# A change to a kernel

A Trainium2 kernel in raw Bass. Each change is traced through the code before it is run; then its result is given, and at the end why.

## The inputs

From the reference program:

~~~python
kernel_name = 'mk_decoder_preln_d4_seqx_r8_9e159d'
~~~

The reference program's inputs, by name, type and shape:

~~~text
x: float32 [8, 256, 128]
ctx_1024: float32 [8, 64, 128]
mask_1xSxS2_if1: int32 [1, 256, 64]
L0_attn_Wq: float32 [128, 128]
L0_attn_Wk: float32 [128, 128]
L0_attn_Wv: float32 [128, 128]
L0_attn_Wo: float32 [128, 128]
L0_attn_norm_w: float32 [16]
L0_xattn_Wq: float32 [128, 128]
L0_xattn_bq: float32 [128]
L0_xattn_Wk: float32 [128, 128]
L0_xattn_bk: float32 [128]
L0_xattn_Wv: float32 [128, 128]
L0_xattn_bv: float32 [128]
L0_xattn_Wo: float32 [128, 128]
L0_xattn_bo: float32 [128]
L0_ffn_weight: float32 [128, 128]
L0_ffn_bias: float32 [128]
L1_attn_W_kv: float32 [128, 32]
L1_attn_g_kv: float32 [32]
L1_attn_W_kdec: float32 [32, 128]
L1_attn_W_vdec: float32 [32, 128]
L1_attn_W_q: float32 [128, 64]
L1_attn_W_qdec: float32 [64, 128]
L1_attn_W_krope: float32 [128, 512]
L1_attn_W_qrope: float32 [64, 512]
L1_attn_W_o: float32 [128, 128]
L1_ffn_centroids: float32 [16, 128]
L1_ffn_expert_biases: float32 [16]
L1_ffn_Wr: float32 [16, 128, 128]
L1_ffn_br: float32 [16, 128]
L1_ffn_Ws: float32 [2, 128, 128]
L1_ffn_bs: float32 [2, 128]
L2_attn_q_proj_weight: float32 [128, 128]
L2_attn_k_proj_weight: float32 [128, 128]
L2_attn_v_proj_weight: float32 [128, 128]
L2_attn_o_proj_weight: float32 [128, 128]
L2_xattn_Wq: float32 [128, 128]
L2_xattn_bq: float32 [128]
L2_xattn_Wk: float32 [128, 128]
L2_xattn_bk: float32 [128]
L2_xattn_Wv: float32 [128, 128]
L2_xattn_bv: float32 [128]
L2_xattn_Wo: float32 [128, 128]
L2_xattn_bo: float32 [128]
L2_ffn_router_w: float32 [64, 128]
L2_ffn_e_bias: float32 [64]
L2_ffn_gate_w: float32 [64, 128, 64]
L2_ffn_up_w: float32 [64, 128, 64]
L2_ffn_down_w: float32 [64, 64, 128]
L2_ffn_sh_gate_w: float32 [128, 256]
L2_ffn_sh_up_w: float32 [128, 256]
L2_ffn_sh_down_w: float32 [256, 128]
L3_attn_wq: float32 [128, 128]
L3_attn_wk: float32 [128, 128]
L3_attn_wv: float32 [128, 128]
L3_attn_wo: float32 [128, 128]
L3_attn_norm1_w: float32 [128]
L3_attn_norm2_w: float32 [128]
L3_attn_w1: float32 [512, 128]
L3_attn_w2: float32 [128, 512]
L3_attn_w3: float32 [512, 128]
L3_xattn_Wq: float32 [128, 128]
L3_xattn_bq: float32 [128]
L3_xattn_Aq: float32 [16, 128]
L3_xattn_Bq: float32 [128, 16]
L3_xattn_Wf: float32 [256, 128]
L3_xattn_bf: float32 [256]
L3_xattn_Af: float32 [16, 128]
L3_xattn_Bf: float32 [256, 16]
L3_xattn_Wp: float32 [128, 128]
L3_xattn_bp: float32 [128]
L3_xattn_Ap: float32 [16, 128]
L3_xattn_Bp: float32 [128, 16]
L3_ffn_Wr: float32 [8, 128]
L3_ffn_W1: float32 [8, 512, 128]
L3_ffn_b1: float32 [8, 512]
L3_ffn_W2: float32 [8, 128, 512]
L3_ffn_b2: float32 [8, 128]
~~~

## The kernel

This version passes the check below. Parts that the changes do not touch are left out, as marked.

~~~python
from contextlib import ExitStack, contextmanager
import numpy as np
import concourse.bass as bass
from concourse import mybir
F32 = mybir.dt.float32
F32R = mybir.dt.float32r
BF16 = mybir.dt.bfloat16
I32 = mybir.dt.int32
ALU = mybir.AluOpType
ACT = mybir.ActivationFunctionType
X = mybir.AxisListType.X
ds = bass.ds
P = 128
B = 8
S = 256
T = S // P
TILES = B * T
C = 64
NEG = -1.0e30
LN_EPS = 1e-5
class Steps:
    def __init__(self, eng, sem, turn, per_turn):
        self.eng, self.sem, self.turn, self.per_turn, self.n = eng, sem, turn, per_turn, 0
# ... lines 24 to 26 left out
    def settle(self):
        self.eng.wait_ge(self.sem, self.turn * self.per_turn + self.n)
# ... lines 29 to 34 left out
        def sem(what):
            sems.append(own.enter_context(nc.semaphore(f"{name}_{what}")))
            return sems[-1]
# ... lines 38 to 45 left out
def inverse_root(own, v, y, a):
    dve = own.eng
# ... lines 48 to 59 left out
def norm_scales(dve, net, sem):
    own = Steps(dve, sem, 0, NORM_STEPS)
    st = net.stats
    half, d = net.norm_a[:], net.norm_b[:]
    own.done(dve.tensor_tensor(half, st[:, :, 1], st[:, :, 4], ALU.add))
# ... lines 65 to 67 left out
    own.done(dve.tensor_scalar(net.mean[:], half, 0.5, None, ALU.mult))
# ... lines 69 to 81 left out
def residual(own, net, b, y, tiles=T):
    dve = own.eng
    rows = net.x[:, ds(b * tiles, tiles), :]
    own.done(dve.tensor_tensor(rows, rows, y, ALU.add))
# ... lines 86 to 89 left out
def linear_attention(nc, net):
    H, D, G = 8, 16, 2
    J = H // G
# ... lines 93 to 95 left out
    with layer(nc, "l0a") as (sem, sb):
# ... lines 97 to 99 left out
        kT = sb("kT", [P, G, S])
        qT = sb("qT", [P, G, J, S])
        v1 = sb("v1", [P, T, H, 32])
# ... lines 103 to 110 left out
        cleared = sem("cleared")
# ... lines 112 to 127 left out
        with nc.Block() as block:
            @block.gpsimd
            def _(pool):
                pool.memset(qT[:], 0.0).then_inc(cleared, 1)
                pool.memset(v1[:], 0.0).then_inc(cleared, 1)
                pool.wait_ge(cleared, 2)
                pool.memset(v1[:, :, :, D:D + 1], 1.0).then_inc(cleared, 1)
            @block.tensor
            def _(pe):
                pe.wait_ge(net.loaded["L0_attn"], 16)
                pe.wait_ge(net.loaded["consts"], 16)
                with pe.Fori(0, B) as b:
# ... lines 140 to 153 left out
                    for i, (k, q) in enumerate(((0, 0), (1, 1), (0, 1))):
                        for g in range(G):
                            last = pe.matmul(ps[:, s_bank[i] + g, :], kT[:, g, k * P:(k + 1) * P],
                                             qT[:, g, :, q * P:(q + 1) * P], start=True, stop=True)
# ... lines 158 to 160 left out
                    for g in range(G):
                        for k in range(T):
                            for j in range(J):
# ... lines 164 to 168 left out
                                last = pe.matmul(out, v1[:, k, hd, :], rhs, start=(k == 0), stop=(k == T - 1))
# ... lines 170 to 185 left out
            def _(act):
                act.wait_ge(cleared, 3)
                with act.Fori(0, B) as b:
                    act.wait_ge(hT_psum, b + 1)
                    act.copy(hT[:], hT_ps).then_inc(hT_ready, 1)
                    act.wait_ge(qkv_psum, b + 1)
                    for j in range(J):
                        rows = slice(32 * j, 32 * j + 32)
                        act.copy(qT[rows, :, j, :], q_ps[rows, :].rearrange("p (g s) -> p g s", g=G)).then_inc(q_ready, 1)
                    act.wait_ge(s_psum, 3 * b + 3)
                    act.copy(sT[:, :, P:S], bank_pair(s_bank[2])).then_inc(s_full, 1)
                    act.wait_ge(o_psum, b + 1)
                    act.copy(oT[:], o_ps).then_inc(oT_ready, 1)
# ... lines 199 to 201 left out
                    act.copy(onT[:], onT_ps).then_inc(onT_ready, 1)
            @block.vector
            def _(dve):
# ... lines 205 to 207 left out
                dve.wait_ge(cleared, 3)
                norm_scales(dve, net, norm_step)
                dve.wait_ge(norm_step, NORM_STEPS)
                with dve.Fori(0, B) as b:
# ... lines 212 to 214 left out
                    dve.tensor_copy(kT[:].rearrange("p g s -> p (g s)"), k_ps).then_inc(kv_ready, 1)
                    dve.tensor_copy(v1[:, :, :, 0:D], v_ps.rearrange("p (t h d) -> p t h d", t=T, h=H)).then_inc(kv_ready, 1)
                    for i, at in enumerate((0, S)):
                        dve.wait_ge(s_psum, 3 * b + i + 1)
                        dve.tensor_tensor(sT[:, :, at:at + P], bank_pair(s_bank[i]),
                                          tril_kq.unsqueeze(1).to_broadcast([P, H, P]), ALU.mult).then_inc(s_diag, 1)
# ... lines 221 to 228 left out
                    own.done(dve.tensor_tensor(o[:], ov[:, :, 0:D], rden[:].unsqueeze(2).to_broadcast([P, T * H, D]), ALU.mult))
# ... lines 230 to 236 left out
                    own.done(dve.tensor_tensor(sq[:], o[:], var[:].unsqueeze(2).to_broadcast([P, T * H, D]), ALU.mult))
                    own.settle()
                    dve.tensor_tensor(o[:], sq[:], w["norm_w"].unsqueeze(1).to_broadcast([P, T * H, D]), ALU.mult).then_inc(on_ready, 1)
# ... lines 240 to 242 left out
H16, D8 = 16, 8
PAIRS = H16 // 2
SLOT = P // 2
def in_turn(eng, steps):
    def turn(b, behind=True, ahead=True):
        for lead, step in steps:
            if (lead < 0 and not behind) or (lead > 0 and not ahead):
                continue
            step(b + lead)
    for lead, step in steps:
        if lead > 0:
            step(0)
    turn(0, behind=False)
    with eng.Fori(1, B - 1) as b:
        turn(b)
    turn(B - 1, ahead=False)
    for lead, step in steps:
        if lead < 0:
            step(B - 1)
def is_first(b):
    return isinstance(b, int) and b == 0
def split_maxima(dve, b, nmax, nrest, mparts, m_step, m_ready):
    dve.tensor_copy(mparts[:, :, 0:H16], nmax[:]).then_inc(m_ready, 1)
    dve.wait_ge(m_ready, 3 * b + 1)
    dve.tensor_tensor(nrest[:], nmax[:], mparts[:, :, 0:H16], ALU.subtract).then_inc(m_step, 1)
    dve.wait_ge(m_step, b + 1)
    dve.tensor_copy(mparts[:, :, H16:2 * H16], nrest[:]).then_inc(m_ready, 1)
    dve.wait_ge(m_ready, 3 * b + 2)
    dve.tensor_tensor(mparts[:, :, 2 * H16:3 * H16], nrest[:], mparts[:, :, H16:2 * H16], ALU.subtract).then_inc(m_ready, 1)
class SplitProjections:
    dtype = BF16
    expands = 0
    scale = D8 ** -0.5
    K_PARTS, Q_PARTS = ((0, 0, 3), (1, 3, 6), (2, 6, 8)), ((0, 0, 8), (1, 1, 8), (2, 2, 6))
    def __init__(self, net, name, sem, sb, ps):
# ... lines 278 to 289 left out
        self.tok = sb("tok", [P, 2, T * H16, SLOT], BF16)
        self.h_ready, self.hT_psum, self.hT_ready = sem("h_ready"), sem("hT_psum"), sem("hT_ready")
        self.wait_slot = None
        self.qk_psum, self.v_psum, self.v_ready = sem("qk_psum"), sem("v_psum"), sem("v_ready")
# ... lines 294 to 296 left out
        self.tok_psum, self.chunks = None, 2
# ... lines 298 to 315 left out
    def act_input(self, act, b):
        act.wait_ge(self.hT_psum, b + 1)
        act.copy(self.hT[:], self.hT_ps).then_inc(self.hT_ready, 1)
    def act_values(self, act, b):
        act.wait_ge(self.v_psum, b + 1)
        act.wait_ge(self.v_ready, b)
        act.copy(self.v[:], self.v_ps).then_inc(self.v_taken, 1)
    def dve_input(self, dve, b):
        normalise(dve, self.net, b, self.h, self.h_ready)
    def dve_split(self, dve, b):
# ... lines 326 to 328 left out
        if self.rope:
            qk = self.qk_ps.rearrange("p (n t c) -> p n t c", n=2, t=T)
            for t in range(T):
                own.done(dve.tensor_tensor(self.qk[:, :, t, :], qk[:, :, t, :],
                                           self.w["cos"][:, t * P:(t + 1) * P].unsqueeze(1).to_broadcast([P, 2, P]), ALU.mult))
# ... lines 334 to 336 left out
            for e in range(2):
                own.done(dve.tensor_tensor(rot[:, :, :, e], swapped[:, :, :, 1 - e],
                                           sines[:, :, e].unsqueeze(1).to_broadcast([P, 2, T * P // 2]), ALU.mult))
# ... lines 340 to 353 left out
        dve.wait_ge(self.tok_psum, self.chunks * b)
        for n, places in enumerate((self.Q_PARTS, self.K_PARTS)):
            for i, at, _ in places:
                part = self.part[:, i, n, :].rearrange("p (h d) -> p h d", d=D8)
                slots8 = self.tok[:, n, :, :].rearrange("p h (c d) -> p h c d", d=D8)
# ... lines 359 to 363 left out
                dve.tensor_copy(dst, part.unsqueeze(2).to_broadcast([P, T * H16, reps, D8])).then_inc(self.tok_ready, 1)
    TOK_PARTS = 6
def self_attention(nc, net, name, Projections, finish, finish_steps, before=None):
# ... lines 367 to 369 left out
    with layer(nc, name) as (sem, sb):
        prep = Projections(net, name, sem, sb, ps)
        norm_step, cleared = sem("norm_step"), sem("cleared")
        dt = prep.dtype
        qT = sb("qT", [P, PAIRS, S], dt)
        kT = sb("kT", [P, PAIRS, 2, S], dt)
        v1 = sb("v1", [P, T, H16, 32])
        pT0 = sb("pT0", [P, H16, S])
        pT1 = sb("pT1", [P, H16, P])
        nmax = sb("nmax", [P, T, H16])
        nrest = sb("nrest", [P, T, H16])
        mparts = sb("mparts", [P, T, P], BF16)
        mT = sb("mT", [P, S], BF16)
        oT = sb("oT", [P, 4, S])
        rden = sb("rden", [P, T * H16, 1])
# ... lines 385 to 391 stand in the diff
        mT_psum, mT_ready, s2_psum, s2_read = sem("mT_psum"), sem("mT_ready"), sem("s2_psum"), sem("s2_read")
        o_psum, oT_ready, oTT_psum, on_ready = sem("o_psum"), sem("oT_ready"), sem("oTT_psum"), sem("on_ready")
        onT_psum, onT_ready, y_psum, tail_step = sem("onT_psum"), sem("onT_ready"), sem("y_psum"), sem("tail_step")
        def slot(i):
            return ps[:, 2 * (i % 2):2 * (i % 2) + 2, :]
        wide = 2 if dt == F32 else 1
        o_ps = ps[:, 4:6, :].rearrange("p a (g s) -> p (a g) s", s=S)
        mT_ps = ps[:, 5, :].bitcast(BF16)[:, 0:S]
        oTT_ps = ps[:, 4:6, :]
        onT_ps, y_ps = ps[:, 6, 0:S], ps[:, 6, S:S + T * P]
        n_chunks = 2 * wide
        def chunk(i):
            per = wide
# ... lines 405 to 410 stand in the diff
                pool.memset(kT[:], 0.0).then_inc(cleared, 1)
                pool.memset(v1[:], 0.0).then_inc(cleared, 1)
                pool.memset(mparts[:], 0.0).then_inc(cleared, 1)
                pool.wait_ge(cleared, 3)
                pool.memset(v1[:, :, :, D8:D8 + 1], 1.0).then_inc(cleared, 1)
                if prep.expands:
                    prep.pool_clear(pool)
# ... lines 418 to 427 stand in the diff
                def last_exponentials(b, i):
                    if not is_first(b):
                        pe.wait_ge(s2_read, 6 * b - 1 + i)
                prep.wait_slot = lambda _, b, i: last_exponentials(b, i)
                def operand_turn(b):
                    pe.wait_ge(prep.tok_ready, prep.TOK_PARTS * (b + 1))
                    for i in range(n_chunks):
                        n, g0, pairs = chunk(i)
                        out = slot(i).rearrange("p a c -> p (a c)").bitcast(dt)
                        if i < 2:
                            if prep.expands:
                                pe.wait_ge(prep.r_read, 4 * b + 2 * i + 2)
# ... lines 440 to 446 stand in the diff
                                last = pe.transpose(out[:, g * S + t * P:g * S + (t + 1) * P],
                                                    pair.rearrange("p h c -> p (h c)"), ident if dt == F32 else ident_bf)
# ... lines 449 to 455 stand in the diff
                        for a in range(2):
                            out = slot(i)[:, a, :]
                            if i < 2:
                                for c in range(2):
                                    g = 4 * i + 2 * a + c
                                    pe.matmul(out[:, c * S:(c + 1) * S], qT[:, g, 0:P], kT[:, g, :, 0:P],
                                              start=(c == 0), stop=False)
                                last = pe.matmul(out, ident_bf, net.late_keys[:], start=False, stop=True)
                            else:
                                g = 2 * (i - 2) + a
                                pe.matmul(out, qT[:, g, P:S], kT[:, g, :, :], start=True, stop=False)
                                last = pe.matmul(out.rearrange("p (j s) -> p j s", j=2)[:, :, P:S], ident_bf,
                                                 net.late_keys[:, 0:S].rearrange("p (j s) -> p j s", j=2), start=False, stop=True)
# ... lines 469 to 473 left out
                        if not last_batch and i == 3:
                            prep.pe_input(pe, b + 1)
                        if not last_batch and i == 5:
                            prep.pe_project(pe, b + 1)
                def value_turn(b):
                    if not is_first(b):
                        pe.wait_ge(tail_step, finish_steps * (b - 1))
                    prep.pe_values(pe, b)
                def exponent_turn(b):
# ... lines 483 to 488 left out
                    for i in range(6):
# ... lines 490 to 493 left out
                        for a in range(2):
                            out = slot(i)[:, a, :]
                            if i < 4:
                                g = 2 * i + a
                                for j in range(2):
                                    pe.matmul(out[:, j * S:(j + 1) * S], kT[:, g, j, 0:P], qT[:, g, :], start=(j == 0), stop=False)
# ... lines 500 to 502 left out
                            else:
                                for c in range(4):
                                    hd = 8 * (i - 4) + 4 * a + c
                                    pe.matmul(out[:, c * P:(c + 1) * P], kT[:, hd // 2, hd % 2, P:S], qT[:, hd // 2, P:S], start=(c == 0), stop=False)
# ... lines 507 to 509 left out
                def output_group(b, g):
                    if g == 0:
                        pe.wait_ge(s2_read, 6 * (b + 1))
                        pe.wait_ge(prep.v_ready, b + 1)
                    for k in range(T):
                        for j in range(4):
                            hd = 4 * g + j
                            if k == 0:
                                out, rhs = o_ps[32 * j:32 * j + 32, g, :], pT0[:, hd, :]
                            else:
                                out, rhs = o_ps[32 * j:32 * j + 32, g, P:S], pT1[:, hd, :]
                            last = pe.matmul(out, v1[:, k, hd, :], rhs, start=(k == 0), stop=(k == T - 1))
                    if g == 3:
                        last.then_inc(o_psum, 1)
                def last_output_turn(b):
                    if isinstance(b, int) and b == B - 1:
                        for g in range(4):
                            output_group(b, g)
                def rows_turn(b):
                    pe.wait_ge(oT_ready, b + 1)
                    for t in range(T):
# ... lines 531 to 542 stand in the diff
                    last.then_inc(y_psum, 1)
                prep.pe_input(pe, 0)
# ... lines 545 to 564 stand in the diff
                    for i in range(6):
                        act.wait_ge(s2_psum, 6 * b + i + 1)
                        if i < 4:
                            out, shape = pT0[:, 4 * i:4 * i + 4, :], 2
                        else:
                            out, shape = pT1[:, 8 * (i - 4):8 * (i - 4) + 8, :], 4
                        act.activation(out, slot(i).rearrange("p a (h s) -> p (a h) s", h=shape), ACT.Exp,
                                       scale=prep.scale).then_inc(s2_read, 1)
                def output_turn(b):
                    act.wait_ge(o_psum, b + 1)
                    act.copy(oT[:], o_ps).then_inc(oT_ready, 1)
                def final_turn(b):
                    act.wait_ge(onT_psum, b + 1)
                    act.copy(onT[:], onT_ps).then_inc(onT_ready, 1)
# ... lines 579 to 585 stand in the diff
                dve.wait_ge(cleared, 4)
                if prep.expands:
                    dve.wait_ge(prep.tok_clear, 2)
                norm_scales(dve, net, norm_step)
                if before:
# ... lines 591 to 596 stand in the diff
                        else:
                            out, shape = nmax[:, 1, 4 * (i - 2):4 * (i - 2) + 4], 2
                        dve.tensor_reduce(out, slot(i).rearrange("p a (h s) -> p (a h) s", h=shape), X, ALU.max,
                                          negate=True).then_inc(s1_read, 1)
                    dve.wait_ge(s1_read, 6 * (b + 1))
                    split_maxima(dve, b, nmax, nrest, mparts, m_step, m_ready)
                def rows_turn(b):
                    dve.wait_ge(oTT_psum, b + 1)
                    ov = oTT_ps.rearrange("p t (h e) -> p (t h) e", e=32)
                    dve.reciprocal(rden[:], ov[:, :, D8:D8 + 1]).then_inc(inverted, 1)
                    dve.wait_ge(inverted, b + 1)
                    dve.tensor_tensor(o[:], ov[:, :, 0:D8], rden[:].to_broadcast([P, T * H16, D8]), ALU.mult).then_inc(on_ready, 1)
                def final_turn(b):
                    dve.wait_ge(y_psum, b + 1)
# ... lines 611 to 619 stand in the diff
    dve = own.eng
    x2 = net.x[:, ds(b * T, T), :]
    own.done(dve.tensor_tensor(x2, x2, y, ALU.add))
    own.settle()
    own.done(dve.tensor_tensor(x2, x2, bias.unsqueeze(1).to_broadcast([P, T, P]), ALU.add))
    own.settle()
    for t in range(T):
        own.done(dve.bn_stats(net.stats[:, ds(b * T + t, 1), :], net.x[:, ds(b * T + t, 1), :]))
def cross_attention(nc, net, name):
    w = net.weights[name]
    lora = "Aq" in w
    scale = D8 ** -0.5
    R = 16
    ident, ident_bf = net.ident, net.ident_bf
    ps = net.psum
    with layer(nc, name) as (sem, sb):
        norm_step, cleared = sem("norm_step"), sem("cleared")
        h, hT = sb("h", [P, T, P]), sb("hT", [P, S])
        low = sb("low", [R, B * C])
        qT = sb("qT", [P, S])
        kT = sb("kT", [P, B * C])
        v = sb("v", [P, B, P])
        kb = sb("kb", [P, H16, C])
        vb = sb("vb", [P, PAIRS, 32])
        pT = sb("pT", [P, PAIRS, S])
        nmax, nrest = sb("nmax", [P, T, H16]), sb("nrest", [P, T, H16])
# ... lines 646 to 648 left out
        o = sb("o", [P, T * PAIRS, 2, D8])
        onT = sb("onT", [P, S])
        k_psum, k_ready, v_psum, v_ready = sem("k_psum"), sem("k_ready"), sem("v_psum"), sem("v_ready")
# ... lines 652 to 660 left out
        def slot(i):
            return ps[:, 2 * i:2 * i + 2, :]
# ... lines 663 to 668 left out
        with nc.Block() as block:
            @block.gpsimd
            def _(pool):
                pool.memset(vb[:], 0.0).then_inc(cleared, 1)
                pool.memset(mparts[:], 0.0).then_inc(cleared, 1)
                pool.wait_ge(cleared, 2)
                pool.memset(vb[0:C, :, 2 * D8:2 * D8 + 1], 1.0).then_inc(cleared, 1)
                pool.memset(vb[C:P, :, 2 * D8 + 1:2 * D8 + 2], 1.0).then_inc(cleared, 1)
                def keys_turn(b):
                    pool.wait_ge(s2_psum, 2 * b)
                    pool.wait_ge(vb_ready, 2 * b)
                    pool.tensor_tensor(kb[:], kT[:, ds(b * C, C)].unsqueeze(1).to_broadcast([P, H16, C]),
                                       net.head_rows.unsqueeze(2).to_broadcast([P, H16, C]), ALU.mult).then_inc(kb_ready, 1)
                def values_turn(b):
                    pool.wait_ge(o_psum, b)
                    pool.wait_ge(kb_ready, b + 1)
                    for j in range(2):
                        pool.wait_ge(vb_ready, 2 * b + j)
                        rows = slice(C * j, C * j + C)
                        pool.tensor_copy(vb[rows, :, D8 * j:D8 * j + D8],
                                         v[rows, ds(b, 1), :].rearrange("p a (g j d) -> p (a g) j d", j=2, d=D8)[:, :, j, :]).then_inc(vb_ready, 1)
                pool.wait_ge(k_ready, 1)
                pool.wait_ge(v_ready, B)
                in_turn(pool, [(0, values_turn), (1, keys_turn)])
            @block.tensor
            def _(pe):
# ... lines 695 to 702 left out
                for b in range(B):
                    if b >= 2:
                        pe.wait_ge(v_ready, b - 1)
# ... lines 706 to 725 left out
                def score_turn(b):
# ... lines 727 to 729 left out
                    for t in range(T):
                        for a in range(2):
                            masked = lora and t == 0
                            last = pe.matmul(slot(t)[:, a, :], qT[:, t * P:(t + 1) * P], kb[:, 8 * a:8 * a + 8, :], start=True, stop=not masked)
                            if masked:
                                last = pe.matmul(slot(t)[:, a, :], ident_bf, net.late_context[:], start=False, stop=True)
                        last.then_inc(s1_psum, 1)
                def exponent_turn(b):
# ... lines 738 to 742 left out
                    for i in range(2):
                        for a in range(2):
                            out = slot(i)[:, a, :]
                            for c in range(2):
                                g = 4 * i + 2 * a + c
                                half = out[:, c * S:(c + 1) * S]
                                pe.matmul(half, kb[:, 2 * g:2 * g + 2, :], qT[:], start=(c == 0), stop=False)
                                last = pe.matmul(half, net.of_pair[:, g, :], mT[:], start=False, stop=(c == 1 and not lora))
# ... lines 751 to 767 left out
                def final_turn(b):
                    pe.wait_ge(on_ready, b + 1)
                    pe.wait_ge(tail_step, final_steps * b)
                    for t in range(T):
                        last = pe.transpose(onT_ps[:, t * P:(t + 1) * P],
                                            o[:, t * PAIRS:(t + 1) * PAIRS, :, :].rearrange("p g j d -> p (g j d)"), ident)
                    last.then_inc(onT_psum, 1)
                    pe.wait_ge(onT_ready, b + 1)
                    if lora:
                        pe.matmul(low_y_ps, w["Ap"], onT[:], start=True, stop=True).then_inc(lowy_psum, 1)
                        pe.wait_ge(lowy_ready, b + 1)
                    for t in range(T):
                        out = y_ps[:, t * P:(t + 1) * P]
                        last = pe.matmul(out, onT[:, t * P:(t + 1) * P], w["Wo"], start=True, stop=not lora)
                        if lora:
                            last = pe.matmul(out, low[:, S + t * P:S + (t + 1) * P], w["Bp"], start=False, stop=True)
                    last.then_inc(y_psum, 1)
                in_turn(pe, [(0, score_turn), (-1, output_turn), (0, exponent_turn), (-1, rows_turn),
                             (1, input_turn), (-1, final_turn), (1, query_turn)])
            @block.scalar
            def _(act):
                act.wait_ge(net.loaded[name], 16)
                act.wait_ge(cleared, 4)
                if lora:
# ... lines 792 to 794 left out
                    for j in range(2):
                        last = act.copy(net.low2[:, :, j * C:(j + 1) * C], low[:].rearrange("p (b c) -> p b c", c=C))
                    last.then_inc(low_ready, 1)
                act.wait_ge(k_psum, 1)
                act.activation(kT[:], ps[:, 1, :], ACT.Identity, bias=w["bk"]).then_inc(k_ready, 1)
                def input_turn(b):
                    act.wait_ge(hT_psum, b + 1)
                    act.copy(hT[:], hT_ps).then_inc(hT_ready, 1)
                def query_turn(b):
# ... lines 804 to 807 left out
                    act.activation(qT[:], q_ps, ACT.Identity, bias=w["bq"]).then_inc(q_ready, 1)
                def exponent_turn(b):
                    act.wait_ge(mT_psum, b + 1)
                    act.copy(mT[:], mT_ps).then_inc(mT_ready, 1)
                    for i in range(2):
                        act.wait_ge(s2_psum, 2 * b + i + 1)
                        act.activation(pT[:, 4 * i:4 * i + 4, :], slot(i).rearrange("p a (c s) -> p (a c) s", c=2), ACT.Exp,
                                       scale=scale).then_inc(s2_read, 1)
                def output_turn(b):
                    act.wait_ge(o_psum, b + 1)
                    act.copy(oT[:], o_ps).then_inc(oT_ready, 1)
                def final_turn(b):
                    act.wait_ge(onT_psum, b + 1)
                    act.copy(onT[:], onT_ps).then_inc(onT_ready, 1)
                    if lora:
                        act.wait_ge(lowy_psum, b + 1)
                        act.mul(low[:, S:2 * S], low_y_ps, 1.0 / R).then_inc(lowy_ready, 1)
                in_turn(act, [(-1, output_turn), (0, exponent_turn), (1, input_turn), (-1, final_turn), (1, query_turn)])
            @block.vector
            def _(dve):
                dve.wait_ge(net.loaded[name], 16)
                dve.wait_ge(cleared, 4)
                norm_scales(dve, net, norm_step)
                for b in range(B):
                    dve.wait_ge(v_psum, b + 1)
                    dve.tensor_tensor(v[:, b, :], ps[:, 3 + b % 2, 0:P], w["bv"], ALU.add).then_inc(v_ready, 1)
                def input_turn(b):
                    normalise(dve, net, b, h, h_ready)
                def score_turn(b):
                    for t in range(T):
                        dve.wait_ge(s1_psum, T * b + t + 1)
                        dve.tensor_reduce(nmax[:, t, :], slot(t).rearrange("p a (h c) -> p (a h) c", c=C), X, ALU.max,
# ... lines 840 to 842 left out
                def rows_turn(b):
                    dve.wait_ge(oTT_psum, b + 1)
                    ov = oTT_ps.rearrange("p (g e) -> p g e", e=32)
                    dve.reciprocal(rden[:], ov[:, :, 2 * D8:2 * D8 + 2]).then_inc(inverted, 1)
                    dve.wait_ge(inverted, b + 1)
                    dve.tensor_tensor(o[:], ov[:, :, 0:2 * D8].rearrange("p g (j d) -> p g j d", j=2),
                                      rden[:].unsqueeze(3).to_broadcast([P, T * PAIRS, 2, D8]), ALU.mult).then_inc(on_ready, 1)
                def final_turn(b):
                    dve.wait_ge(y_psum, b + 1)
                    own = Steps(dve, tail_step, b, final_steps)
                    residual_biased(own, net, b, y_ps.rearrange("p (t d) -> p t d", t=T), w["bo"])
                    own.close()
                in_turn(dve, [(0, score_turn), (1, input_turn), (-1, rows_turn), (-1, final_turn)])
# ... lines 856 to 864 left out
class Router:
# ... lines 866 to 903 left out
    def take_first(self, own, seen, left, n, width):
        dve = own.eng
# ... lines 906 to 916 left out
    def shifts(self, dve, b, logits):
# ... lines 918 to 921 left out
        if self.bias is not None:
            dve.tensor_tensor(raw, logits, self.bias.unsqueeze(1).to_broadcast([P, T, self.E]), ALU.add).then_inc(self.raw_ready, 1)
# ... lines 924 to 927 left out
    def vector(self, dve, b):
# ... lines 929 to 932 left out
        if self.groups:
            dve.wait_ge(self.scored, b + 1)
            own.done(dve.tensor_tensor(seen, scores, self.bias.unsqueeze(1).to_broadcast([P, T, E]), ALU.add))
# ... lines 936 to 949 left out
            own.done(dve.tensor_tensor(grouped, grouped, self.open[:].unsqueeze(3).to_broadcast([P, T, self.groups, width]), ALU.mult))
            own.settle()
            own.done(dve.tensor_tensor(grouped, grouped, self.shut[:].unsqueeze(3).to_broadcast([P, T, self.groups, width]), ALU.add))
            own.settle()
        else:
# ... lines 955 to 957 left out
            own.done(dve.tensor_tensor(seen, scores, self.total[:].unsqueeze(2).to_broadcast([P, T, E]), ALU.mult))
# ... lines 959 to 965 left out
        if self.normed is not None:
# ... lines 967 to 972 left out
            dve.tensor_tensor(self.weights[:], self.weights[:], self.total[:].unsqueeze(2).to_broadcast([P, T, E]),
# ... lines 974 to 987 left out
def mixture(nc, net, name, E=0, take=0, groups=0, normed=None, M=1, kind="gated", shared=0, rows=None):
# ... lines 989 to 994 left out
    def chunk(c):
        return slice(c * CHUNK, (c + 1) * CHUNK)
    with layer(nc, name) as (sem, sb):
# ... lines 998 to 1016 left out
        with nc.Block() as block:
# ... lines 1018 to 1041 left out
            def _(pe):
# ... lines 1043 to 1061 left out
                in_turn(pe, [(1, rows_turn)] + [(0, weights_turn)] * bool(E))
            @block.scalar
            def _(act):
                def rows_turn(b):
# ... lines 1066 to 1069 left out
                    act.copy(hT[:], hT_ps).then_inc(hT_ready, 1)
                    if E:
                        router.scalar(act, b, logits)
                def weights_turn(b):
                    act.wait_ge(wT_psum, b + 1)
                    act.copy(wT[:, ds(b * S, S)], wT_ps).then_inc(wT_ready, 1)
                in_turn(act, [(1, rows_turn)] + [(0, weights_turn)] * bool(E))
            @block.vector
            def _(dve):
                dve.wait_ge(net.loaded[name], 16)
                if rows:
                    rows.scales(dve, norm_step)
# ... lines 1082 to 1140 left out
        with nc.Block() as block:
# ... lines 1142 to 1162 left out
            def _(pe):
# ... lines 1164 to 1168 left out
                def up(s, operands, c, wait):
# ... lines 1170 to 1178 left out
                def down(s, operands, c, start, stop):
                    pe.wait_ge(operands_there, s + 1)
                    product(pe, ps[:, c, :], operands[-1], [t[:, c, :] for t in hiddens], start, stop).then_inc(down_done, 1)
# ... lines 1182 to 1218 left out
            def all_steps(eng, step, loaded=(), split_next=None, close=None):
# ... lines 1220 to 1226 left out
                if E:
                    def body(i, first, last):
                        n = 0
                        for k in range(2):
                            for sems, per in loaded:
                                eng.wait_ge(sems[k], per * (i + 1))
# ... lines 1233 to 1242 left out
            def high_split(eng, copy):
                def split_next(i, k):
                    eng.wait_ge(wt_loaded[k], 16 * (i + 1))
                    if not (is_first(i) and k == 0):
                        eng.wait_ge(down_done, fixed + (i * 2 + k - 1) * group_steps)
                    copy(wt_high[k][:], wt[k][:, 0:M * unit]).then_inc(wt_split[k], 1)
                return split_next
            def low_split(eng):
                def split_next(i, k):
                    eng.wait_ge(wt_split[k], 2 * i + 1)
                    eng.tensor_tensor(wt_low[k][:], wt[k][:, 0:M * unit], wt_high[k][:], ALU.subtract).then_inc(wt_split[k], 1)
# ... lines 1254 to 1256 left out
            def _(act):
                def high(s, c):
                    act.wait_ge(hidden_ready, s + 1)
                    act.copy(hid_high[:, c, :], hidden[:, c, :]).then_inc(hid_high_ready, 1)
# ... lines 1261 to 1276 left out
            def _(dve):
# ... lines 1278 to 1292 left out
                def gelu_step(s, c, k, m, n):
                    dve.wait_ge(act_ready, s + 1)
                    dve.tensor_tensor(hidden[:, c, :], act_out[:, c, :], spread[k][:, chunk(c)], ALU.mult).then_inc(hidden_ready, 1)
                def linear_step(s, c, k, m, n):
                    if n >= 4:
                        dve.wait_ge(down_done, s - 3)
                    if k is None:
                        dve.tensor_scalar(hidden[:, c, :], hT_all[:, chunk(c)], 1.0 / shared, None, ALU.mult).then_inc(hidden_ready, 1)
                    else:
                        dve.tensor_tensor(hidden[:, c, :], hT_all[:, chunk(c)], spread[k][:, chunk(c)], ALU.mult).then_inc(hidden_ready, 1)
# ... lines 1303 to 1313 left out
            def _(pool):
                if gated and E:
                    pool.wait_ge(act_ready, fixed)
                    def body(i, first, last):
                        n = 0
                        for k in range(2):
                            pool.wait_ge(spread_loaded[k], 16 * per_group * (i + 1))
                            for m in range(M):
                                for c in range(CHUNKS):
                                    pool.wait_ge(act_ready, fixed + i * turn + n + 1)
                                    pool.tensor_tensor(hidden[:, c, :], act_out[:, c, :], spread[k][:, chunk(c)], ALU.mult).then_inc(hidden_ready, 1)
# ... lines 1325 to 1339 left out
        with nc.Block() as block:
# ... lines 1341 to 1348 left out
            def _(act):
                for c in range(CHUNKS):
                    if kind == "linear":
                        act.activation(yT[:, c, :], ps[:, c, :], ACT.Identity, bias=shared_bias[:]).then_inc(yT_ready, 1)
                    else:
                        act.copy(yT[:, c, :], ps[:, c, :]).then_inc(yT_ready, 1)
# ... lines 1355 to 1371 left out
def whole_cross(nc, net, name):
# ... lines 1373 to 1377 left out
    with layer(nc, name) as (sem, sb):
        norm_step = sem("norm_step")
        h, hT = sb("h", [P, T, P]), sb("hT", [P, S])
        qT = sb("qT", [P, S]) if projected else hT
        kT = sb("kT", [P, B * C]) if projected else net.ctxT
# ... lines 1383 to 1390 left out
        k_psum, k_ready, v_psum, v_ready, mask_ready = sem("k_psum"), sem("k_ready"), sem("v_psum"), sem("v_ready"), sem("mask_ready")
# ... lines 1392 to 1399 left out
        with nc.Block() as block:
            @block.gpsimd
            def _(pool):
                if projected:
                    pool.wait_ge(v_ready, B)
# ... lines 1405 to 1408 left out
            def _(pe):
                if projected:
                    pe.wait_ge(net.loaded[name], 16)
                    pe.matmul(ps[:, 6, :], w["Wk"], net.ctxT[:], start=True, stop=True).then_inc(k_psum, 1)
                    for b in range(B):
                        if b >= 2:
                            pe.wait_ge(v_ready, b - 1)
                        pe.matmul(ps[0:C, 3 + b % 2, 0:P], net.ctxT[:, b * C:(b + 1) * C], w["Wv"], start=True, stop=True).then_inc(v_psum, 1)
                    pe.wait_ge(v_ready, B)
# ... lines 1418 to 1427 left out
                def score_turn(b):
# ... lines 1429 to 1447 left out
                def final_turn(b):
                    if projected:
                        pe.wait_ge(oT_ready, b + 1)
                        for t in range(T):
                            last = pe.matmul(y_ps[:, t * P:(t + 1) * P], oT[:, t * P:(t + 1) * P], w["Wo"], start=True, stop=True)
                        last.then_inc(y_psum, 1)
                in_turn(pe, [(0, score_turn), (-1, probs_turn), (1, input_turn), (-1, output_turn), (1, query_turn), (-1, final_turn)])
            @block.scalar
            def _(act):
                if projected:
                    act.wait_ge(net.loaded[name], 16)
                    act.wait_ge(k_psum, 1)
                    act.activation(kT[:], ps[:, 6, :], ACT.Identity, bias=w["bk"]).then_inc(k_ready, 1)
                def input_turn(b):
                    act.wait_ge(hT_psum, b + 1)
                    act.wait_ge(s_psum, b)
                    act.copy(hT[:], hT_ps).then_inc(hT_ready, 1)
                def query_turn(b):
                    if projected:
                        act.wait_ge(q_psum, b + 1)
                        act.activation(qT[:], q_ps, ACT.Identity, bias=w["bq"]).then_inc(q_ready, 1)
                def score_turn(b):
# ... lines 1470 to 1472 left out
                def probs_turn(b):
                    act.wait_ge(pT_psum, b + 1)
                    act.copy(pT[:], pT_ps).then_inc(pT_ready, 1)
                def final_turn(b):
                    if projected:
                        act.wait_ge(o_psum, b + 1)
                        act.copy(oT[:], o_ps).then_inc(oT_ready, 1)
                in_turn(act, [(-1, probs_turn), (1, input_turn), (-1, final_turn), (1, query_turn), (0, score_turn)])
            @block.vector
            def _(dve):
                norm_scales(dve, net, norm_step)
                if projected:
# ... lines 1485 to 1489 left out
                    for b in range(B):
                        dve.wait_ge(v_psum, b + 1)
                        dve.tensor_tensor(v[:, b, :], ps[0:C, 3 + b % 2, 0:P], w["bv"][0:C], ALU.add).then_inc(v_ready, 1)
# ... lines 1493 to 1495 left out
                def score_turn(b):
# ... lines 1497 to 1509 left out
                def normed_turn(b):
# ... lines 1511 to 1513 left out
                    dve.tensor_tensor(p[:], p[:], total[:].unsqueeze(2).to_broadcast([P, T, C]), ALU.mult).then_inc(p_normed, 1)
                def final_turn(b):
                    own = Steps(dve, tail_step, b, tail_steps)
                    dve.wait_ge(y_psum, b + 1)
                    rows = y_ps.rearrange("p (t d) -> p t d", t=T)
                    if projected:
                        residual_biased(own, net, b, rows, w["bo"])
                    else:
                        residual(own, net, b, rows)
                    own.close()
# ... lines 1524 to 1539 left out
def quantised_linear(nc, net):
# ... lines 1541 to 1544 left out
    with layer(nc, "L0_ffn") as (sem, sb):
# ... lines 1546 to 1560 left out
        with nc.Block() as block:
# ... lines 1562 to 1577 left out
            def _(act):
                with act.Fori(0, B) as b:
                    act.wait_ge(hqT_psum, b + 1)
                    act.copy(hqT[:], hqT_ps).then_inc(hqT_ready, 1)
# ... lines 1582 to 1620 left out
class LowRankProjections:
    dtype = F32
    expands = 1
    Q_RANK, KV_RANK, ROPE = 64, 32, 32
# ... lines 1625 to 1628 left out
    def __init__(self, net, name, sem, sb, ps):
# ... lines 1630 to 1643 left out
        self.v_psum, self.v_ready, self.step = sem("v_psum"), sem("v_ready"), sem("prep_step")
        self.v, self.v_taken = sb("v", [P, T * P]), sem("v_taken")
        self.tok_ready, self.tok_clear, self.qk_read = sem("tok_ready"), sem("tok_clear"), sem("qk_read")
        self.tok_psum = None
# ... lines 1648 to 1686 left out
    def act_input(self, act, b):
        act.wait_ge(self.hT_psum, b + 1)
        act.wait_ge(self.r_psum, T * b)
        act.copy(self.hT[:], self.hT_ps).then_inc(self.hT_ready, 1)
    def act_expand(self, act, b):
        act.wait_ge(self.cT_psum, b + 1)
        act.copy(self.cT[:], self.cT_ps).then_inc(self.cT_ready, 1)
    def act_values(self, act, b):
        act.wait_ge(self.v_psum, b + 1)
        act.wait_ge(self.v_ready, b)
        act.copy(self.v[:], self.v_ps).then_inc(self.v_taken, 1)
    def dve_input(self, dve, b):
        normalise(dve, self.net, b, self.h, self.h_ready)
# ... lines 1700 to 1715 left out
    def dve_expand(self, dve, b):
        half = self.ROPE // 2
        dve.wait_ge(self.tok_psum, self.chunks * b)
        dve.wait_ge(self.qk_psum, b + 1)
        dve.tensor_copy(self.tok[:, :, :, 0:D8], self.qk_ps.rearrange("p (n h d) -> p n h d", n=2, d=D8)).then_inc(self.qk_read, 1)
        for t in range(T):
            dve.wait_ge(self.r_psum, T * b + t + 1)
            cos = self.w["cos"][:, t * self.ROPE:(t + 1) * self.ROPE]
            sin = self.w["sin"][:, t * self.ROPE:(t + 1) * self.ROPE]
            raw = self.ps[:, 2 * t:2 * t + 2, :].rearrange("p n (h d) -> p n h d", d=self.ROPE)
            for n in range(2):
                dve.tensor_tensor(self.tok[:, n, t * H16:(t + 1) * H16, D8:D8 + self.ROPE], raw[:, n],
                                  cos.unsqueeze(1).to_broadcast([P, H16, self.ROPE]), ALU.mult).then_inc(self.qk_read, 1)
            if t == 0:
                dve.wait_ge(self.tok_ready, self.TOK_PARTS * b)
            for to, source in ((0, half), (half, 0)):
                last = dve.tensor_tensor(self.rot[:, :, t, :, to:to + half], raw[:, :, :, source:source + half],
                                         sin[:, to:to + half].unsqueeze(1).unsqueeze(1).to_broadcast([P, 2, H16, half]), ALU.mult)
                last.then_inc(self.r_read, 1)
            dve.wait_ge(self.qk_read, 5 * b + 3 + 2 * t)
            dve.wait_ge(self.r_read, 4 * b + 2 + 2 * t)
            dve.sem_inc(self.rotated, 1)
def l1_attention(nc, net):
    self_attention(nc, net, "L1_attn", LowRankProjections, residual, RESIDUAL_STEPS)
class NormedProjections(SplitProjections):
# ... lines 1741 to 1757 left out
    def dve_input(self, dve, b):
        normalise(dve, self.net, b, self.plain, self.plain_step)
        dve.wait_ge(self.plain_step, T * (b + 1))
        for t in range(T):
            dve.scalar_tensor_tensor(self.h[:, t, :], self.plain[:, t, :], self.net.root2[:, ds(b * T + t, 1)], self.w["norm1_w"],
                                     ALU.mult, ALU.mult).then_inc(self.h_ready, 1)
# ... lines 1764 to 1776 left out
class SecondNorm:
# ... lines 1778 to 1800 left out
    def rows(self, dve, b, h, ready):
# ... lines 1802 to 1805 left out
def l3_attention(nc, net):
    self_attention(nc, net, "L3_attn", NormedProjections, kept_rows, KEPT_STEPS,
                   before=lambda dve, prep, sem: prep.before(dve, sem))
# ... lines 1809 to 1815 left out
def prologue(nc, net, held):
# ... lines 1817 to 1829 left out
    with layer(nc, "prologue") as (sem, sb):
        moments, made, ctx_loaded, ctx_psum, ctx_ready = sem("moments"), sem("made"), sem("ctx_loaded"), sem("ctx_psum"), sem("ctx_ready")
        with nc.Block() as block:
# ... lines 1833 to 1837 left out
            def _(pool):
                pool.wait_ge(net.loaded["consts"], 16)
                pool.tensor_copy(net.ident_bf, consts["ident"]).then_inc(made, 1)
                for wide, field, times in ((net.late_keys, "late_keys", 4), (net.early_queries, "early_queries", 4),
                                           (net.late_context, "late_context", 8), (net.early_rows, "early_rows", 2)):
                    n = consts[field].shape[1]
                    pool.tensor_copy(wide[:].rearrange("p (g s) -> p g s", s=n),
                                     consts[field].unsqueeze(1).to_broadcast([P, times, n])).then_inc(made, 1)
                pool.tensor_copy(net.of_head[:], consts["of_head"].unsqueeze(2).to_broadcast([P, 16, P])).then_inc(made, 1)
                pool.tensor_copy(net.of_pair[:].rearrange("p g (j c) -> p (g j) c", j=2),
                                 consts["of_head"].unsqueeze(2).to_broadcast([P, 16, C])).then_inc(made, 1)
# ... lines 1849 to 1856 left out
            def _(act):
                act.wait_ge(ctx_psum, 1)
                act.copy(net.ctxT[:], net.psum[:, 0, :]).then_inc(ctx_ready, 1)
                act.wait_ge(ctx_ready, 1)
                for j in range(2):
                    act.copy(net.ctxT2[:, :, j * C:(j + 1) * C], net.ctxT[:].rearrange("p (b c) -> p b c", c=C)).then_inc(ctx_ready, 1)
# ... lines 1863 to 1867 left out
def program(nc, inputs, fields, out, names=tuple(LAYERS)):
    with ExitStack() as held:
# ... lines 1870 to 1885 left out
        for name in packs:
            width = inputs[name].shape[1]
            tiles[name] = held.enter_context(nc.sbuf_tensor(f"w_{name}", [P, width], F32))
# ... lines 1889 to 1898 left out
        for half in range(2):
            nc.sync.dma_start(net.x[:, half * B:(half + 1) * B, :], x_dram[:, half * B:(half + 1) * B, :]).then_inc(net.loaded["x"], 16)
# ... lines 1901 to 1917 left out
def placed(w, row, rows=P):
# ... lines 1919 to 2000 left out
def expert_layouts(a, name):
    if name == "L1_ffn":
        return a["L1_ffn_Wr"].transpose(2, 0, 1)
    if name == "L2_ffn":
        E, D, H = a["L2_ffn_gate_w"].shape
# ... lines 2006 to 2045 left out
~~~

## The check

Each version is built for the chip and then run in the instruction-level simulator with its race detector on. The run must end, and the outputs must be finite and agree with the reference within bounds. A version can fail by a data race, a semaphore race, a deadlock, NaN or inf, wrong values, a read of memory that it has not written, or a refusal by the build. The simulator fills memory that was never written with NaN and refuses most reads of bytes that still belong to an earlier tile.

## Change 1, to the kernel above

~~~diff
--- before.py
+++ after.py
@@ -385,7 +385,8 @@
         o = sb("o", [P, T * H16, D8])
         onT = sb("onT", [P, S])
         inverted = sem("inverted")
-        tok_psum, operands = sem("tok_psum"), sem("operands")
+        tok_psum = sem("tok_psum")
+        operands = [sem("operands_act"), sem("operands_dve")]
         prep.tok_psum = tok_psum
         assert prep.chunks == 2 * (2 if dt == F32 else 1)
         s1_psum, s1_read, m_step, m_ready = sem("s1_psum"), sem("s1_read"), sem("m_step"), sem("m_ready")
@@ -405,6 +406,17 @@
             n, part = i // per, i % per
             pairs = PAIRS // per
             return n, part * pairs, pairs
+        def copy_operands(eng, copy, b, j):
+            for i in range(n_chunks):
+                n, g0, pairs = chunk(i)
+                src = slot(i).rearrange("p a c -> p (a c)").bitcast(dt)[:, 0:pairs * S].rearrange("p (g s) -> p g s", g=pairs)
+                eng.wait_ge(tok_psum, n_chunks * b + i + 1)
+                if n == 0:
+                    half = slice(j * pairs // 2, (j + 1) * pairs // 2)
+                    copy(qT[:, g0:g0 + pairs, :][:, half, :], src[:, half, :]).then_inc(operands[j], 1)
+                else:
+                    rows = slice(j * SLOT, (j + 1) * SLOT)
+                    copy(kT[rows, g0:g0 + pairs, j, :], src[rows]).then_inc(operands[j], 1)
         with nc.Block() as block:
             @block.gpsimd
             def _(pool):
@@ -418,10 +430,11 @@
                 with pool.Fori(0, B) as b:
                     if prep.expands:
                         prep.pool_add(pool, b)
-                    pool.wait_ge(cleared, 4)
                     pool.wait_ge(prep.v_taken, b + 1)
                     pool.wait_ge(o_psum, b)
-                    pool.tensor_copy(v1[:, :, :, 0:D8], prep.v[:].rearrange("p (t h d) -> p t h d", t=T, h=H16)).then_inc(prep.v_ready, 1)
+                    pool.wait_ge(cleared, 4)
+                    pool.tensor_tensor(v1[:, :, :, 0:D8], prep.v[:].rearrange("p (t h d) -> p t h d", t=T, h=H16),
+                                       v1[:, :, :, D8:D8 + 1].to_broadcast([P, T, H16, D8]), ALU.mult).then_inc(prep.v_ready, 1)
             @block.tensor
             def _(pe):
                 pe.wait_ge(net.loaded[name], 16)
@@ -440,7 +453,8 @@
                             else:
                                 last_exponentials(b, i)
                         else:
-                            pe.wait_ge(operands, n_chunks * b + i - 1)
+                            for half in operands:
+                                pe.wait_ge(half, n_chunks * b + i - 1)
                         for g in range(pairs):
                             for t in range(T):
                                 pair = prep.tok[:, n, t * H16 + 2 * (g0 + g):t * H16 + 2 * (g0 + g) + 2, :]
@@ -449,7 +463,8 @@
                         last.then_inc(tok_psum, 1)
                 def score_turn(b):
                     last_batch = isinstance(b, int) and b == B - 1
-                    pe.wait_ge(operands, n_chunks * (b + 1))
+                    for half in operands:
+                        pe.wait_ge(half, n_chunks * (b + 1))
                     for i in range(6):
                         if i >= 2:
                             pe.wait_ge(s1_read, 6 * b + i - 1)
@@ -531,12 +546,13 @@
                         for g in range(4):
                             last = pe.transpose(oTT_ps[:, t, g * P:(g + 1) * P], oT[:, g, t * P:(t + 1) * P], ident)
                     last.then_inc(oTT_psum, 1)
-                def final_turn(b):
+                def columns_turn(b):
                     pe.wait_ge(on_ready, b + 1)
                     for t in range(T):
                         last = pe.transpose(onT_ps[:, t * P:(t + 1) * P],
                                             o[:, t * H16:(t + 1) * H16, :].rearrange("p h d -> p (h d)"), ident)
                     last.then_inc(onT_psum, 1)
+                def final_turn(b):
                     pe.wait_ge(onT_ready, b + 1)
                     for t in range(T):
                         last = pe.matmul(y_ps[:, t * P:(t + 1) * P], onT[:, t * P:(t + 1) * P], w["Wo"], start=True, stop=True)
@@ -545,20 +561,10 @@
                 prep.pe_project(pe, 0)
                 in_turn(pe, [(0, score_turn), (-1, last_output_turn), (0, exponent_turn),
                              (-1, rows_turn)] + [(1, lambda b: prep.pe_expand(pe, b))] * prep.expands
-                             + [(1, operand_turn), (-1, final_turn)])
+                             + [(-1, columns_turn), (1, operand_turn), (-1, final_turn)])
             @block.scalar
             def _(act):
                 act.wait_ge(cleared, 4)
-                def operand_turn(b):
-                    for i in range(n_chunks):
-                        n, g0, pairs = chunk(i)
-                        src = slot(i).rearrange("p a c -> p (a c)").bitcast(dt)[:, 0:pairs * S].rearrange("p (g s) -> p g s", g=pairs)
-                        act.wait_ge(tok_psum, n_chunks * b + i + 1)
-                        if n == 0:
-                            act.copy(qT[:, g0:g0 + pairs, :], src).then_inc(operands, 1)
-                        else:
-                            act.copy(kT[0:SLOT, g0:g0 + pairs, 0, :], src[0:SLOT])
-                            act.copy(kT[SLOT:P, g0:g0 + pairs, 1, :], src[SLOT:P]).then_inc(operands, 1)
                 def exponent_turn(b):
                     act.wait_ge(mT_psum, b + 1)
                     act.copy(mT[:], mT_ps).then_inc(mT_ready, 1)
@@ -579,7 +585,7 @@
                 in_turn(act, [(0, lambda b: prep.act_values(act, b)),
                               (1, lambda b: prep.act_input(act, b)), (-1, output_turn), (0, exponent_turn)]
                              + [(1, lambda b: prep.act_expand(act, b))] * prep.expands
-                             + [(1, operand_turn), (-1, final_turn)])
+                             + [(-1, final_turn), (1, lambda b: copy_operands(act, act.copy, b, 0))])
             @block.vector
             def _(dve):
                 dve.wait_ge(net.loaded[name], 16)
@@ -591,6 +597,8 @@
                     before(dve, prep, sem("before_step"))
                 def score_turn(b):
                     for i in range(6):
+                        if i == 2 and not (isinstance(b, int) and b == B - 1):
+                            prep.dve_input(dve, b + 1)
                         dve.wait_ge(s1_psum, 6 * b + i + 1)
                         if i < 2:
                             out, shape = nmax[:, 0, 8 * i:8 * i + 8], 4
@@ -611,9 +619,11 @@
                     own = Steps(dve, tail_step, b, finish_steps)
                     finish(own, net, b, y_ps.rearrange("p (t d) -> p t d", t=T))
                     own.close()
-                in_turn(dve, [(1, lambda b: prep.dve_input(dve, b)), (0, score_turn),
+                prep.dve_input(dve, 0)
+                in_turn(dve, [(0, score_turn),
                               (1, lambda b: prep.dve_split(dve, b)), (-1, rows_turn)]
-                             + [(1, lambda b: prep.dve_expand(dve, b))] * prep.expands + [(-1, final_turn)])
+                             + [(1, lambda b: prep.dve_expand(dve, b))] * prep.expands
+                             + [(1, lambda b: copy_operands(dve, dve.tensor_copy, b, 1)), (-1, final_turn)])
 def l2_attention(nc, net):
     self_attention(nc, net, "L2_attn", SplitProjections, residual, RESIDUAL_STEPS)
 def residual_biased(own, net, b, y, bias):
~~~

### Trace

**Step 1. Hunks in order.**
- `operands` becomes a list of two semaphores, one per copying engine.
- `copy_operands(eng, copy, b, j)` is new. It reads `slot(i)` (banks 0-3) and writes half of `qT`, or half the partitions of `kT`, incrementing `operands[j]`.
- Pool: `cleared` wait moves down; `tensor_copy` into `v1[..., 0:D8]` becomes a multiply by `v1[..., D8:D8+1]`.
- PE `operand_turn` and `score_turn` wait on both semaphores.
- PE `final_turn` is split; `columns_turn` (o to `onT_ps`, bank 6) runs before `operand_turn`.
- ACT: old `operand_turn` removed; `final_turn(b-1)` now precedes its copies.
- DVE: `dve_input(b+1)` moves into `score_turn` at i == 2, with `dve_input(0)` called up front.
- DVE: `copy_operands(..., 1)` comes before `final_turn`.

**Step 2. Do the two halves cover every operand byte?** F32: `wide` = 2, `n_chunks` = 4, `pairs` = 4. Halves are 0:2 for j=0 and 2:4 for j=1. BF16: `pairs` = 8, halves 0:4 and 4:8. All of `qT` is covered. For `kT`, j=0 writes rows 0:64 at index 0 and j=1 rows 64:128 at index 1, the same blocks as the two removed ACT copies. The remaining blocks stay zero from `pool.memset(kT[:], 0.0)`; ACT and DVE both hold `wait_ge(cleared, 4)`. Chunk 3 in F32 has n=1, part=1, g0=4, pairs 4:8, as before. Shapes agree on both sides.

**Step 3. Can ACT and DVE collide in a PSUM bank?** The Trainium skill on PSUM says two engines, even both reading, must not share a bank and 32-partition quadrant. A slot is two 2 KiB banks. F32 q chunk: two pairs are 2·256·4 = 2048 bytes, so ACT reads the first bank and DVE the second. BF16 q chunk: four pairs are 4·256·2 = 2048 bytes, the same split. k chunks: both banks are read by both engines, but on partitions 0-63 against 64-127, which are different quadrants; the page measures that as clean.

Could ACT lag on chunk 0 while DVE reads chunk 2, both slot 0? Chunk 2's transposes wait for `n_chunks * b + i - 1` = 4b+1 on each semaphore, so both finished chunk 0 first. Chunk 3 needs 4b+2 on each. In BF16 the two chunks use different slots. No shared bank and quadrant arises.

**Step 4. Semaphore counts.** Each `operands[j]` rises once per chunk by one engine: after batch 0 it is 4 (F32) or 2 (BF16). `score_turn(0)` waits 4 or 2; `score_turn(7)` waits 32 or 16, the final totals. There is one incrementer per semaphore, so no wait can be met by another engine's increment. `tok_psum` has one incrementer (PE) and two waiters, each at `n_chunks * b + i + 1`.

**Step 5. Overwriting `qT`/`kT` while PE still reads.** Copies for b+1 follow `tok_psum`, incremented by a PE transpose issued after `exponent_turn(b)`. The TensorE page says matmuls complete in program order, so the reads of batch b are over. Slots 0 and 1 are refilled by the next `score_turn` only after both semaphore totals. The DVE operands here are one PSUM input and an SBUF output, legal for `tensor_copy`.

**Step 6. Pool multiply.** Who writes the ones column before the first read? `pool.memset(v1[:, :, :, D8:D8 + 1], 1.0)` raises `cleared` to 4, and `pool.wait_ge(cleared, 4)` stands just above the multiply. Column 8 is not in the output columns 0:8, so it stays one over all batches. PE reads of that column alongside are reads only. Overwrite of values still waits `o_psum` ≥ b, and `prep.v` is guarded by `v_taken`. All operands are SBUF fp32 with [P, T, H16, D8] shapes; v·1 equals v.

**Step 7. Moved `dve_input`.** Batches: 0 up front, 1 in `score_turn(0)`, b+1 in the loop for b = 1..6, none at 7, so 0..7 once each. Could it deadlock with `prep.pe_input(pe, b + 1)` at PE i == 3? PE i = 0,1 need only operands; DVE reduces those, normalises b+1, then waits `6 * b + 3`. PE i=2 waits `s1_read` 6b+1, i=3 waits 6b+2: both were given before the normalise. PE then finds `h_ready` coming without any further DVE wait on PE in the printed lines. `dve_split(b+1)` still follows. `normalise` itself is left out, but its overwrite of `h` now falls later than before.

**Step 8. Queue order for deadlock, middle trip b = 3.**
- PE: score 3, exponent 3, rows 2, expand 4, columns 2, operands 4, final 2.
- ACT: values 3, input 4, output 2, exponent 3, expand 4, final 2, copies 4.
- DVE: score 3, split 4, rows 2, expand 4, copies 4, final 2.

Columns 2 needs `on_ready` 3 from DVE rows 2, ahead of DVE expand. ACT final 2 needs columns 2 only. PE operands 4 need DVE expand or split, then both copiers, ACT being past final 2. PE final 2 needs `onT_ready` 3, already behind. DVE final 2 needs PE final 2. First trip: expand 0, operands 0 and copies 0 agree across queues. Last: columns 7 and final 7 follow rows 7 everywhere. There is no cycle.

**Step 9. Earlier columns and bank 6.** Does `onT_ps` get written while `y_ps` of the previous batch is read? Columns 2 waits `on_ready` 3; DVE rows 2 comes after final 1, the same chain that guarded the old transposes. ACT's read of `onT_ps` for batch 1 ended before PE final 1 passed `onT_ready`. The new ACT read overlaps only PE writes to slots in banks 0-3. `o` and `onT` keep their orders: DVE rows 3 follows final 2's `y_psum`, and `onT` is rewritten only after `onT_psum`, behind PE's earlier matmuls.

One place differs: in the low-rank layer, columns now run before DVE has finished `self.qk_ps` in `dve_expand`, which the old order put after `tok_ready`. A `qk_ps` in bank 6 would be unguarded. Its view, 2·32·8 = 512 fp32, fills one bank, and the line placing it is left out; no printed line puts it in bank 6. This stays open. For split projections `dve_split` precedes `rows_turn`, so `on_ready` covers it.

**Step 10. Weighing.** No printed line shows a fault. The riskiest new access is two engines reading one PSUM slot; it is closed by `half`, which gives each a separate bank, `rows`, which gives each separate quadrants, and `for half in operands:` before refilling. The residual doubt is the unseen bank of the low-rank `qk_ps`, which would give a data race. The forecast is a pass.

Verdict before the run: it passes the check (chance of passing: 80 in 100).

### Result

The version passed the check.

## Why change 1 passed

A near version failed with a semaphore race:

~~~text
SemaphoreRace: DVE (I-2105) increments semaphore 198:L1_attn_operands from 2 to 3 and is not ordered after PE (I-1166)'s wait for it >= 2, which can be met by Activation (I-1876) (incremented it to 2) and also by this update: on hardware the wait may pass after either.
~~~

From that version to this one:

~~~diff
--- before.py
+++ after.py
@@ -386,5 +386,6 @@
         onT = sb("onT", [P, S])
         inverted = sem("inverted")
-        tok_psum, operands = sem("tok_psum"), sem("operands")
+        tok_psum = sem("tok_psum")
+        operands = [sem("operands_act"), sem("operands_dve")]
         prep.tok_psum = tok_psum
         assert prep.chunks == 2 * (2 if dt == F32 else 1)
@@ -413,8 +414,8 @@
                 if n == 0:
                     half = slice(j * pairs // 2, (j + 1) * pairs // 2)
-                    copy(qT[:, g0:g0 + pairs, :][:, half, :], src[:, half, :]).then_inc(operands, 1)
+                    copy(qT[:, g0:g0 + pairs, :][:, half, :], src[:, half, :]).then_inc(operands[j], 1)
                 else:
                     rows = slice(j * SLOT, (j + 1) * SLOT)
-                    copy(kT[rows, g0:g0 + pairs, j, :], src[rows]).then_inc(operands, 1)
+                    copy(kT[rows, g0:g0 + pairs, j, :], src[rows]).then_inc(operands[j], 1)
         with nc.Block() as block:
             @block.gpsimd
@@ -453,5 +454,6 @@
                                 last_exponentials(b, i)
                         else:
-                            pe.wait_ge(operands, 2 * (n_chunks * b + i - 1))
+                            for half in operands:
+                                pe.wait_ge(half, n_chunks * b + i - 1)
                         for g in range(pairs):
                             for t in range(T):
@@ -462,5 +464,6 @@
                 def score_turn(b):
                     last_batch = isinstance(b, int) and b == B - 1
-                    pe.wait_ge(operands, 2 * n_chunks * (b + 1))
+                    for half in operands:
+                        pe.wait_ge(half, n_chunks * (b + 1))
                     for i in range(6):
                         if i >= 2:
~~~

The change lets ACT and DVE each copy half of every chunk out of `slot(i)`, so PE must know that both halves are done before it refills a slot or reads `qT` and `kT`. The easiest place to break is the count behind that wait.

In the near version both engines ran `.then_inc(operands, 1)` on one semaphore, and PE waited `pe.wait_ge(operands, 2 * (n_chunks * b + i - 1))`. At b = 0, i = 2 that is a wait for 2. One engine running ahead can supply both counts, or one from each can. The message reports that the source of the count is not fixed: PE's wait for >= 2 "can be met by Activation (I-1876)" and "also by this update", DVE's increment from 2 to 3. A total of 2 therefore does not show that each engine finished chunk 0. The rule comes from the message.

In the passing version `operands = [sem("operands_act"), sem("operands_dve")]` gives each semaphore one incrementing engine, `.then_inc(operands[j], 1)` feeds it, and `for half in operands:` makes PE wait for each. At b = 0, i = 2 each wait is for 1, which only that engine's chunk 0 copy supplies. The slot reads themselves stay apart by bank for `half` and by partitions 0-63 and 64-127 for `rows`.

The trace in hindsight. The decisive step is 4, "one incrementer per semaphore", with step 3's wait of 4b+1 on each semaphore at F32 chunk 2. The recounted totals hold: 4 or 2 per batch, 32 or 16 at the end.

Step 9 is right that nothing printed now holds the columns until DVE has finished `self.qk_ps` in `dve_expand`. Step 10's "The residual doubt" is only that the bank is unprinted; the pass settles that doubt for the checker, not for a chip. Step 4 is incomplete in "two waiters, each at `n_chunks * b + i + 1`": DVE also waits on `tok_psum` at `self.chunks * b` in `dve_split` and `dve_expand`, which does not change the verdict. Step 7 left `normalise`, and step 9 the bank of `qk_ps`, to left-out lines.

Step 3 holds on BF16 too: "In BF16 the two chunks use different slots" is right, since `n_chunks` is 2.

To carry over. When a copy that one engine signalled is split over two engines, check that the consumer waits on a count from each engine: a doubled threshold on one shared semaphore can be met by one engine running ahead.
